# A change to a kernel

A Trainium2 kernel in raw Bass. Each change is traced through the code before it is run; then its result is given, and at the end why.

## The inputs

From the reference program:

~~~python
kernel_name = 'mk_flamingo_gated_d2_seqx_r2_3e72f8'
~~~

The reference program's inputs, by name, type and shape:

~~~text
x: float32 [2, 2048, 512]
ctx_1024: float32 [2, 154, 512]
mask_BxSxS2_ik0: int32 [2, 2048, 154]
g_xattn: float32 [2]
g_ffn: float32 [2]
L0_xattn_wq_w: float32 [512, 512]
L0_xattn_wk_w: float32 [512, 512]
L0_xattn_wv_w: float32 [512, 512]
L0_xattn_dense_w: float32 [512, 512]
L0_xattn_wq_b: float32 [512]
L0_xattn_wk_b: float32 [512]
L0_xattn_wv_b: float32 [512]
L0_xattn_dense_b: float32 [512]
L0_ffn_W1: float32 [512, 2048]
L0_ffn_b1: float32 [2048]
L0_ffn_W2: float32 [2048, 512]
L0_ffn_b2: float32 [512]
L1_xattn_Wq: float32 [512, 512]
L1_xattn_bq: float32 [512]
L1_xattn_Wk: float32 [512, 512]
L1_xattn_bk: float32 [512]
L1_xattn_Wv: float32 [512, 512]
L1_xattn_bv: float32 [512]
L1_xattn_qn_scale: float32 [512]
L1_xattn_qn_bias: float32 [512]
L1_xattn_kn_scale: float32 [512]
L1_xattn_kn_bias: float32 [512]
L1_xattn_vn_scale: float32 [512]
L1_xattn_vn_bias: float32 [512]
L1_xattn_Wo: float32 [512, 512]
L1_xattn_bo: float32 [512]
L1_ffn_w1: float32 [512, 2048]
L1_ffn_b1: float32 [2048]
L1_ffn_w2: float32 [2048, 512]
L1_ffn_b2: float32 [512]
~~~

## The kernel

This version passes the check below. Parts that the changes do not touch are left out, as marked.

~~~python
import concourse.bass as bass
from concourse import mybir
from concourse.alu_op_type import AluOpType as ALU
from contextlib import ExitStack
from dataclasses import dataclass
import numpy as np
DT = mybir.dt
F32, F32R, BF16, F16, I32 = DT.float32, DT.float32r, DT.bfloat16, DT.float16, DT.int32
ACT = mybir.ActivationFunctionType
AX = mybir.AxisListType
B, S, D = 2, 2048, 512
KEYS, HEADS, DH = 154, 16, 32
INNER = 2048
P = 128
KT = D // P
MT = INNER // P
GH = P // DH
CHUNK = 512
QT = CHUNK // P
CPB = S // CHUNK
NCH = B * CPB
TAIL = KEYS - P
SLOT = 32
KPAD = P + SLOT
BIG = float(2.0 ** 100)
LN_EPS, HEAD_LN_EPS = 1e-5, 1e-6
ROUND_256 = float(1.5 * 2 ** 15)
ROUND_4 = float(1.5 * 2 ** 21)
HALF_STEP = 0.125
ROUND_IN = ROUND_256 + HALF_STEP
TO_GRID = ROUND_4 - ROUND_IN - HALF_STEP
ONE = 1
ONES_COL = 31
def hi_lo_matmul(nc, out, lhs, rhs, first, last):
    passes = ((0, 0), (0, 1), (1, 0))
    for n, (a, b) in enumerate(passes):
        done = nc.tensor.matmul(out, lhs[a], rhs[b], start=first and n == 0,
                                stop=last and n == len(passes) - 1)
    return done
@dataclass
# ... lines 41 to 48 left out
class Named:
    def __init__(self, nc, ctx, prefix):
        self.nc, self.ctx, self.prefix, self.sems = nc, ctx, prefix, []
        ctx.callback(self.end)
    def start_at_one(self):
        for i, sem in enumerate(self.sems):
            (self.nc.gpsimd, self.nc.sync, self.nc.vector, self.nc.scalar)[i % 4].sem_inc(sem, ONE)
        self.nc.all_engine_barrier()
    def end(self):
        self.nc.clear_and_free_semaphores(self.sems)
        self.nc.all_engine_barrier()
    def sb(self, name, shape, dt=F32):
        return self.ctx.enter_context(self.nc.sbuf_tensor(f"{self.prefix}_{name}", shape, dt))
    def ps(self, name, shape, dt=F32):
        return self.ctx.enter_context(self.nc.psum_tensor(f"{self.prefix}_{name}", shape, dt))
    def sem(self, name):
        self.sems.append(self.nc.alloc_semaphore(f"{self.prefix}_{name}"))
        return self.sems[-1]
# ... lines 67 to 72 left out
        def _(sp):
            sp.dma_start(ident[:, :], ident_dram).then_inc(loaded, 16)
            sp.dma_start(gates[:, :], gates_dram).then_inc(loaded, 16)
        @block.scalar
        def _(act):
            act.wait_ge(loaded, 32)
            nc.scalar.activation(gates[:, :], gates[:, :], ACT.Tanh).then_inc(cast, 1)
            nc.scalar.activation(ident_bf[:, :], ident[:, :], ACT.Copy).then_inc(cast, 1)
# ... lines 81 to 250 left out
def attention_phase(nc, pre, w, ident, ident_bf, gate, norm, masked, wq, wd, keys, src, dst):
    with ExitStack() as ctx:
# ... lines 253 to 263 left out
        QB = 1 if norm else 2
# ... lines 265 to 271 left out
        RB = 2
# ... lines 273 to 313 left out
        NS = HEADS + KT
        NM = KT * QT
# ... lines 316 to 321 left out
            def load(it):
                if it:
                    sp.wait_ge(xT_ps, KT * it)
                sp.dma_start(x_in[:, :, :], src_v[it]).then_inc(x_loaded, 16)
            def load_masks(it):
                if it:
                    sp.wait_ge(mask_done, it)
                    sp.wait_ge(maskT_done, it)
                sp.dma_start(mask_in[:, :, :], w["mask"][it].rearrange("q p k -> p q k"))\
                    .then_inc(mask_loaded, 16)
                sp.dma_start(maskT_in[:, :, :], w["maskT"][it]).then_inc(mask_loaded, 16)
            def load_residual(it):
                if it:
                    sp.wait_ge(stored, 16 * it)
                sp.dma_start(xg[:, :, :], src_v[it]).then_inc(xg_loaded, 16)
            def store(it):
                sp.wait_ge(y_done, QT * it + QT)
                sp.dma_start(dst_v[it], xg[:, :, :]).then_inc(stored, 16)
# ... lines 340 to 356 left out
                if it + 2 < NCH:
                    load(it + 2)
                    if masked:
                        load_masks(it + 2)
                if it:
                    store(it - 1)
                    load_residual(it)
            store(last)
            sp.wait_ge(stored, 16 * NCH)
        @block.gpsimd
        def _(pool):
            nc.gpsimd.memset(minus_half[:, :], -0.5).then_inc(zeroed, 1)
            nc.gpsimd.memset(eps[:, 0:QT], LN_EPS).then_inc(zeroed, 1)
            nc.gpsimd.memset(eps[:, QT:2 * QT], HEAD_LN_EPS).then_inc(zeroed, 1)
            nc.gpsimd.memset(maxes[:, :, :], 0.0).then_inc(zeroed, 1)
            pool.wait_ge(zeroed, 4)
            nc.gpsimd.memset(maxes[:, :, ONES_COL:ONES_COL + 1], -1.0).then_inc(ones_set, 1)
            def rstd_of(it, mv_done, eps_done, done, m, r, e):
                pool.wait_ge(mv_done, QT * it + QT)
                nc.gpsimd.tensor_tensor(r[:, :], m[:, :, 1], e, ALU.add).then_inc(eps_done, 1)
                pool.wait_ge(eps_done, it + 1)
                nc.gpsimd.tensor_tensor(r[:, :], r[:, :], minus_half[:, :], ALU.pow)\
                    .then_inc(done, 1)
            def x_rstd_of(it):
                rstd_of(it, x_mv, x_eps, x_rstd, mv, rstd, eps[:, 0:QT])
            def q_rstd_of(it):
                rstd_of(it, q_agg, q_eps, q_rs, q_mv, q_rstd, eps[:, QT:2 * QT])
            def add_gate_bias(it):
                pool.wait_ge(xg_loaded, 16 * it + 16)
                nc.gpsimd.tensor_tensor(xg[:, :, :], xg[:, :, :],
                                        gate_bias[:, :].unsqueeze(1).broadcast_to([P, QT, D]),
                                        ALU.add).then_inc(xg_done, 1)
            def widen(it, ts):
                pool.wait_ge(recip_done, it + 1)
                for t in ts:
                    if KT * it + t >= RB:
                        pool.wait_ge(rT_ps, KT * it + t - RB + 1)
                    nc.gpsimd.tensor_copy(
                        r_wide[:, t % RB, :, :].rearrange("p q (j d) -> p (q j) d", j=GH),
                        rs[:, t, :, :].rearrange("p q j -> p (q j)").unsqueeze(2)
                        .broadcast_to([P, QT * GH, DH])).then_inc(widened, 1)
            x_rstd_of(0)
            pool.wait_ge(consts_in, n_consts)
            nc.gpsimd.tensor_scalar(gate_bias[:, :], gate_bias[:, :], gate, None, ALU.mult)\
                .then_inc(gate_bias_done, 1)
            if norm:
                q_rstd_of(0)
            x_rstd_of(1)
            pool.wait_ge(gate_bias_done, 1)
            for it in range(NCH):
                if it:
                    widen(it - 1, range(RB))
                    add_gate_bias(it - 1)
                if norm and it < last:
                    q_rstd_of(it + 1)
                if it + 2 < NCH:
                    x_rstd_of(it + 2)
                if it:
                    widen(it - 1, range(RB, KT))
            widen(last, range(KT))
            add_gate_bias(last)
        @block.scalar
        def _(act):
            act.wait_ge(consts_in, n_consts)
            for h in range(2):
                nc.scalar.activation(pick[:, h * KT:(h + 1) * KT, :],
                                     p_main[:, 0, h, :].rearrange("p (t c) -> p t c", c=P), ACT.Copy)\
                    .then_inc(pick_done, 1)
            act.wait_ge(pick_done, 2)
            def xT_front(it, ks):
                for k in ks:
                    act.wait_ge(xT_ps, KT * it + k + 1)
                    nc.scalar.activation(xT[0][:, k, :], bank[k % 2][:, :], ACT.Copy)\
                        .then_inc(xT_hi, 1)
            def q_front(it, ts):
                for t in ts:
                    act.wait_ge(q_ps, KT * it + t + 1)
                    nc.scalar.activation(qT[it % QB][0][:, t, :], bank[t % 2][:, :], ACT.Identity,
                                         bias=q_col[:, 1, t:t + 1]).then_inc(q_hi, 1)
            def q_front_norm(it):
                for t in range(KT):
                    act.wait_ge(qT_ps, KT * it + t + 1)
                    if KT * it + t >= 2:
                        act.wait_ge(q_lo, KT * it + t - 1)
                    nc.scalar.activation(q_full[:, t % 2, :], bank[t % 2][:, :], ACT.Identity,
                                         scale=q_col[:, 0, t:t + 1], bias=q_col[:, 1, t:t + 1])\
                        .then_inc(q_filled, 1)
                    act.wait_ge(q_filled, KT * it + t + 1)
                    nc.scalar.activation(qT[0][0][:, t, :], q_full[:, t % 2, :], ACT.Copy)\
                        .then_inc(q_hi, 1)
            def neg_front(it):
                act.wait_ge(neg_ps, it + 1)
                nc.scalar.activation(negT[:, :], sums[:, :], ACT.Copy, scale=-1.0)\
                    .then_inc(neg_done, 1)
            def exps_tail(it):
                for t in range(KT):
                    act.wait_ge(score_ps, NS * it + t + 1)
                    if it:
                        act.wait_ge(p_used, KT * (it - 1) + t + 1)
                    nc.scalar.activation(p_tail[:, t, :], score[:, t, :], ACT.Exp).then_inc(exp_done, 1)
            def exps_main(it, t):
                if KT * it + t >= 2:
                    act.wait_ge(p_used, KT * it + t - 1)
                for j in range(GH):
                    act.wait_ge(score_ps, NS * it + KT + GH * t + j + 1)
                    nc.scalar.activation(p_main[:, t % 2, j, :], score[:, j, :], ACT.Exp)\
                        .then_inc(exp_done, 1)
            def c_evict(it, t):
                act.wait_ge(c_ps, KT * it + t + 1)
                if it >= 2:
                    act.wait_ge(cT_lo, KT * (it - 2) + t + 1)
                nc.scalar.activation(c_sb[:, it % 2, t, :], values[:, :], ACT.Copy).then_inc(c_out, 1)
            def s_evict(it):
                act.wait_ge(p_used, KT * it + KT)
                if it:
                    act.wait_ge(sT_ps, it)
                nc.scalar.activation(s_sb[:, :], sums[:, :], ACT.Copy).then_inc(s_out, 1)
            def cT_back(it, ts):
                for t in ts:
                    act.wait_ge(c_normed, KT * it + t + 1)
                    nc.scalar.activation(cT[0][:, t, :], c_sb[:, it % 2, t, :], ACT.Copy)\
                        .then_inc(cT_hi, 1)
            xT_front(0, range(KT))
            if norm:
                q_front_norm(0)
            else:
                q_front(0, range(KT))
            for it in range(NCH):
                more = it < last
                if more:
                    xT_front(it + 1, (0, 1))
                neg_front(it)
                if more:
                    xT_front(it + 1, (2, 3))
                exps_tail(it)
                exps_main(it, 0)
                if more and not norm:
                    q_front(it + 1, (0, 1))
                exps_main(it, 1)
                c_evict(it, 0)
                if more and not norm:
                    q_front(it + 1, (2, 3))
                exps_main(it, 2)
                c_evict(it, 1)
                exps_main(it, 3)
                if it:
                    cT_back(it - 1, (0, 1))
                c_evict(it, 2)
                if more and norm:
                    q_front_norm(it + 1)
                if it:
                    cT_back(it - 1, (2, 3))
                c_evict(it, 3)
                s_evict(it)
            cT_back(last, range(KT))
        @block.vector
        def _(dve):
            def norm_stats(it):
                dve.wait_ge(x_loaded, 16 * it + 16)
                for q in range(QT):
                    nc.vector.bn_stats(stats[:, q, :], x_in[:, q, :]).then_inc(x_stats, 1)
                dve.wait_ge(x_stats, QT * it + QT)
                nc.vector.memset(hold[:, :], 0.0)
                for q in range(QT):
                    nc.vector.bn_aggr(mv[:, q, :], stats[:, q, :]).then_inc(x_mv, 1)
            def norm_apply(it):
                dve.wait_ge(x_rstd, it + 1)
                for q in range(QT):
                    nc.vector.tensor_scalar(x_in[:, q, :], x_in[:, q, :], mv[:, q, 0:1],
                                            rstd[:, q:q + 1], ALU.subtract, ALU.mult)\
                        .then_inc(x_norm, 1)
            def mask_front(it):
                dve.wait_ge(mask_loaded, 32 * it + 32)
                if it:
                    dve.wait_ge(max_ps, NM * it)
                nc.vector.tensor_scalar(mask_add[:, :, :], mask_in[:, :, :], 0, -BIG,
                                        ALU.is_equal, ALU.mult).then_inc(mask_done, 1)
            def maskT_front(it):
                if it:
                    dve.wait_ge(score_ps, NS * it)
                nc.vector.tensor_scalar(maskT_add[:, :, :], maskT_in[:, :, :], 0, -BIG,
                                        ALU.is_equal, ALU.mult).then_inc(maskT_done, 1)
            def xT_front(it):
                for k in range(KT):
                    dve.wait_ge(xT_hi, KT * it + k + 1)
                    nc.vector.tensor_tensor(xT[1][:, k, :], bank[k % 2][:, :],
                                            xT[0][:, k, :].bitcast(F32), ALU.subtract)\
                        .then_inc(xT_lo, 1)
            def q_front(it, ts):
                for t in ts:
                    hi, lo = qT[it % QB]
                    dve.wait_ge(q_hi, KT * it + t + 1)
                    nc.vector.scalar_tensor_tensor(lo[:, t, :], bank[t % 2][:, :],
                                                   q_col[:, 1, t:t + 1],
                                                   hi[:, t, :].bitcast(F32), ALU.add,
                                                   ALU.subtract).then_inc(q_lo, 1)
            def q_rows_front(it, qs):
                for q in qs:
                    dve.wait_ge(q_ps, QT * it + q + 1)
                    nc.vector.tensor_tensor(qn[:, q, :], bank[q % 2][:, :], q_rows[:, :], ALU.add)\
                        .then_inc(q_row, 1)
                    dve.wait_ge(q_row, QT * it + q + 1)
                    nc.vector.bn_stats(q_stats[:, q, :], qn[:, q, :]).then_inc(q_st, 1)
            def q_norm_stats(it):
                dve.wait_ge(q_st, QT * it + QT)
                nc.vector.memset(hold[:, :], 0.0)
                for q in range(QT):
                    nc.vector.bn_aggr(q_mv[:, q, :], q_stats[:, q, :]).then_inc(q_agg, 1)
            def q_norm_apply(it):
                dve.wait_ge(q_rs, it + 1)
                for q in range(QT):
                    nc.vector.tensor_scalar(qn[:, q, :], qn[:, q, :], q_mv[:, q, 0:1],
                                            q_rstd[:, q:q + 1], ALU.subtract, ALU.mult)\
                        .then_inc(q_norm, 1)
            def qT_front(it):
                for t in range(KT):
                    dve.wait_ge(q_hi, KT * it + t + 1)
                    nc.vector.tensor_tensor(qT[0][1][:, t, :], q_full[:, t % 2, :],
                                            qT[0][0][:, t, :].bitcast(F32), ALU.subtract)\
                        .then_inc(q_lo, 1)
            def max_of(it, m):
                t, q = m // QT, m % QT
                dve.wait_ge(max_ps, NM * it + m + 1)
                heads = score[:, 2 * (m % 2):2 * (m % 2) + 2, 0:2 * KEYS]\
                    .rearrange("p a (h k) -> p a h k", h=2)
                to = maxes[:, q, :].rearrange("p (j c) -> p j c", c=DH)[:, :, t]
                nc.vector.tensor_reduce(to, heads, AX.X, ALU.max).then_inc(max_done, 1)
            def c_back(it, ts):
                for t in ts:
                    u = KT * it + t
                    c = c_sb[:, it % 2, t, :]
                    dve.wait_ge(rT_ps, u + 1)
                    nc.vector.tensor_tensor(c, c, bank[t % 2][:, :], ALU.mult).then_inc(c_normed, 1)
                    if t != ts[0]:
                        lo_of(it, t - 1)
                lo_of(it, ts[-1])
            def lo_of(it, t):
                dve.wait_ge(cT_hi, KT * it + t + 1)
                nc.vector.tensor_tensor(cT[1][:, t, :], c_sb[:, it % 2, t, :],
                                        cT[0][:, t, :].bitcast(F32), ALU.subtract).then_inc(cT_lo, 1)
            def recip_of(it):
                dve.wait_ge(sT_ps, it + 1)
                s = sums[:, 0:QT * HEADS].rearrange("p (q t j) -> p q t j", q=QT, t=KT)
                nc.vector.reciprocal(rs[:, :, :, :].rearrange("p t q j -> p q t j"), s)\
                    .then_inc(recip_done, 1)
            def y_back(it, q):
                if q == 0:
                    dve.wait_ge(xg_done, it + 1)
                dve.wait_ge(y_ps, QT * it + q + 1)
                nc.vector.scalar_tensor_tensor(xg[:, q, :], bank[q % 2][:, :], gate, xg[:, q, :],
                                               ALU.mult, ALU.add).then_inc(y_done, 1)
            dve.wait_ge(zeroed, 4)
            norm_stats(0)
            norm_apply(0)
            dve.wait_ge(consts_in, n_consts)
            xT_front(0)
            if norm:
                q_rows_front(0, range(QT))
                q_norm_stats(0)
                q_norm_apply(0)
            else:
                q_front(0, range(KT))
            norm_stats(1)
            if masked:
                mask_front(0)
                maskT_front(0)
            if norm:
                qT_front(0)
            norm_apply(1)
            dve.wait_ge(ones_set, 1)
            for m in range(NM):
                max_of(0, m)
            for it in range(NCH):
                more, ahead = it < last, it + 2 < NCH
                if more:
                    xT_front(it + 1)
                if it:
                    recip_of(it - 1)
                if more:
                    for half in ((0, 1), (2, 3)):
                        if norm:
                            q_rows_front(it + 1, half)
                        else:
                            q_front(it + 1, half)
                        if ahead and not norm and half[0] == 0:
                            norm_stats(it + 2)
                    if norm:
                        q_norm_stats(it + 1)
                if ahead and norm:
                    norm_stats(it + 2)
                if more and norm:
                    q_norm_apply(it + 1)
                if more and masked:
                    mask_front(it + 1)
                if ahead:
                    norm_apply(it + 2)
                if it:
                    c_back(it - 1, (0, 1))
                if more and norm:
                    qT_front(it + 1)
                if it:
                    c_back(it - 1, (2, 3))
                for m in range(NM):
                    if more:
                        max_of(it + 1, m)
                    if m == 3 and more and masked:
                        maskT_front(it + 1)
                    if it and m in (7, 11):
                        y_back(it - 1, m // 4 - 1)
                if it:
                    y_back(it - 1, 2)
                    y_back(it - 1, 3)
            recip_of(last)
            c_back(last, range(KT))
            for q in range(QT):
                y_back(last, q)
        @block.tensor
        def _(pe):
            q_free = q_filled if norm else q_lo
            def xT_front(it, ks):
                if ks[0] == 0:
                    pe.wait_ge(x_norm, QT * it + QT)
                for k in ks:
                    if k >= 2:
                        pe.wait_ge(xT_lo, KT * it + k - 1)
                    elif it >= 3:
                        pe.wait_ge(y_done, QT * (it - 3) + 3 + k)
                    elif it:
                        pe.wait_ge(q_free, KT * (it - 1) + 3 + k)
                    for q in range(QT):
                        done = nc.tensor.transpose(bank[k % 2][:, q * P:(q + 1) * P],
                                                   x_in[:, q, k * P:(k + 1) * P], ident[:, :])
                    done.then_inc(xT_ps, 1)
            def q_front(it, ts):
                pe.wait_ge(xT_lo, KT * it + KT)
                for t in ts:
                    if t >= 2:
                        pe.wait_ge(q_row if norm else q_lo, KT * it + t - 1)
                    for k in range(KT):
                        if norm:
                            lhs = [x[:, k, t * P:(t + 1) * P] for x in xT]
                            rhs = [x[:, k * D:(k + 1) * D] for x in wq]
                        else:
                            lhs = [x[:, k * D + t * P:k * D + (t + 1) * P] for x in wq]
                            rhs = [x[:, k, :] for x in xT]
                        done = hi_lo_matmul(nc, bank[t % 2][:, :], lhs, rhs, k == 0, k == KT - 1)
                    done.then_inc(q_ps, 1)
            def qT_front(it):
                pe.wait_ge(q_norm, QT * it + QT)
                for t in range(KT):
                    if t >= 2:
                        pe.wait_ge(q_filled, KT * it + t - 1)
                    elif it >= 2:
                        pe.wait_ge(c_normed, KT * (it - 2) + t + 1)
                    for q in range(QT):
                        done = nc.tensor.transpose(bank[t % 2][:, q * P:(q + 1) * P],
                                                   qn[:, q, t * P:(t + 1) * P], ident[:, :])
                    done.then_inc(qT_ps, 1)
            def max_of(it, m):
                t, q, b = m // QT, m % QT, it // CPB
                if m == 0 and masked:
                    pe.wait_ge(mask_done, it + 1)
                if q == 0:
                    pe.wait_ge(q_hi, KT * it + t + 1)
                if m >= 2:
                    pe.wait_ge(max_done, NM * it + m - 1)
                elif it:
                    pe.wait_ge(exp_done, NS * it)
                for a in range(2):
                    to = score[:, 2 * (m % 2) + a, 0:2 * KEYS].rearrange("p (h k) -> p h k", h=2)
                    if masked:
                        nc.tensor.matmul(to, ident_bf[:, :], mask_add[:, q, :].unsqueeze(1)
                                         .broadcast_to([P, 2, KEYS]), start=True, stop=False)
                    done = nc.tensor.matmul(to, qT[it % QB][0][:, t, q * P:(q + 1) * P],
                                            keys.bd[:, b, t, 2 * a:2 * a + 2, :],
                                            start=not masked, stop=True)
                done.then_inc(max_ps, 1)
            def neg_front(it):
                pe.wait_ge(max_done, NM * it + NM)
                if it:
                    pe.wait_ge(s_out, it)
                for q in range(QT):
                    done = nc.tensor.transpose(sums[:, q * P:(q + 1) * P], maxes[:, q, :], ident[:, :])
                done.then_inc(neg_ps, 1)
            def scores_tail(it):
                b = it // CPB
                hi, lo = qT[it % QB]
                pe.wait_ge(q_lo, KT * it + KT)
                if masked:
                    pe.wait_ge(maskT_done, it + 1)
                for t in range(KT):
                    if masked:
                        nc.tensor.matmul(score[:, t, :], ident_bf[:, :], maskT_add[:, 1, :],
                                         start=True, stop=False)
                    kt = [x[:, b, t].rearrange("p j k -> p (j k)") for x in (keys.tail_hi, keys.tail_lo)]
                    hi_lo_matmul(nc, score[:, t, :], kt, [hi[:, t, :], lo[:, t, :]], not masked, False)
            def scores_tail_max(it):
                pe.wait_ge(neg_done, it + 1)
                for t in range(KT):
                    nc.tensor.matmul(score[:, t, :], pick[:, KT + t, :], negT[:, :], start=False,
                                     stop=True).then_inc(score_ps, 1)
            def scores_main(it, t):
                b = it // CPB
                rows = [slice(DH * j, DH * (j + 1)) for j in range(GH)]
                q2 = qT[it % QB]
                k2 = (keys.hi, keys.lo)
                if masked:
                    for j in range(GH):
                        pe.wait_ge(exp_done, NS * it + GH * t + j + 1)
                        nc.tensor.matmul(score[:, j, :], ident_bf[:, :], maskT_add[:, 0, :],
                                         start=True, stop=False)
                for i, (a, c) in enumerate(((0, 0), (0, 1), (1, 0))):
                    for j in range(GH):
                        if i == 0 and not masked:
                            pe.wait_ge(exp_done, NS * it + GH * t + j + 1)
                        nc.tensor.matmul(score[:, j, :], k2[a][rows[j], b, t, 0:P], q2[c][rows[j], t, :],
                                         start=i == 0 and not masked, stop=False)
                for j in range(GH):
                    nc.tensor.matmul(score[:, j, :], pick[rows[j], t, :], negT[rows[j], :],
                                     start=False, stop=True).then_inc(score_ps, 1)
            def values_of(it, t):
                b = it // CPB
                for part in range(3):
                    values_part(it, b, t, part)
            def values_part(it, b, t, part):
                if part == 0:
                    pe.wait_ge(exp_done, NS * it + KT + GH * (t + 1))
                    if KT * it + t:
                        pe.wait_ge(c_out, KT * it + t)
                    nc.tensor.matmul(values[:, :], keys.v_tail[:, b, t, :], p_tail[:, t, :],
                                     start=True, stop=False, skip_group_check=True)
                if part == 1:
                    for j in range(GH):
                        head = GH * t + j
                        done = nc.tensor.matmul(values[DH * j:DH * (j + 1), :],
                                                keys.v_main[:, b, DH * head:DH * (head + 1)],
                                                p_main[:, t % 2, j, :], start=False, stop=True,
                                                skip_group_check=True)
                    done.then_inc(c_ps, 1)
                if part == 2:
                    if t == 0 and it:
                        pe.wait_ge(recip_done, it)
                    for j in range(GH):
                        done = nc.tensor.matmul(sums[DH * j:DH * (j + 1), :], e_main[:, t, :],
                                                p_main[:, t % 2, j, :], start=t == 0,
                                                stop=t == KT - 1, skip_group_check=True)
                    if t == 0:
                        for g in range(KT):
                            done = nc.tensor.matmul(sums[DH * g:DH * (g + 1), :], e_tail[:, :],
                                                    p_tail[:, g, :], start=False, stop=False,
                                                    skip_group_check=True)
                    done.then_inc(p_used, 1)
            def sums_front(it):
                pe.wait_ge(s_out, it + 1)
                if it < last:
                    pe.wait_ge(neg_done, it + 2)
                for q in range(QT):
                    done = nc.tensor.matmul(sums[:, q * HEADS:(q + 1) * HEADS],
                                            s_sb[:, q * P:(q + 1) * P], gather[:, :],
                                            start=True, stop=True)
                done.then_inc(sT_ps, 1)
            def recips(it, ts):
                for t in ts:
                    pe.wait_ge(widened, KT * it + t + 1)
                    if t < 2 and it + 2 < NCH:
                        pe.wait_ge(q_row if norm else q_lo, KT * (it + 2) + t + 3)
                    elif t < 2 and it:
                        pe.wait_ge(y_done, QT * (it - 1) + 3 + t)
                    elif norm and it + 2 < NCH:
                        pe.wait_ge(q_filled, KT * (it + 2) + t + 1)
                    else:
                        pe.wait_ge(c_normed, KT * it + t - 1)
                    for q in range(QT):
                        done = nc.tensor.transpose(bank[t % 2][:, q * P:(q + 1) * P],
                                                   r_wide[:, t % RB, q, :],
                                                   ident[:, :])
                    done.then_inc(rT_ps, 1)
            def y_back(it, i):
                q, k = i // KT, i % KT
                if i == 0:
                    pe.wait_ge(cT_lo, KT * it + KT)
                if k == 0 and q >= 2:
                    pe.wait_ge(y_done, QT * it + q - 1)
                done = hi_lo_matmul(nc, bank[q % 2][:, :], [x[:, k, q * P:(q + 1) * P] for x in cT],
                                    [x[:, k * D:(k + 1) * D] for x in wd], k == 0, k == KT - 1)
                if k == KT - 1:
                    done.then_inc(y_ps, 1)
            pe.wait_ge(pick_done, 2)
            xT_front(0, range(KT))
            q_front(0, range(KT))
            if norm:
                qT_front(0)
            for m in range(NM):
                max_of(0, m)
            for it in range(NCH):
                more = it < last
                if more:
                    xT_front(it + 1, (0, 1))
                neg_front(it)
                scores_tail(it)
                if more:
                    xT_front(it + 1, (2, 3))
                scores_tail_max(it)
                scores_main(it, 0)
                if it:
                    sums_front(it - 1)
                if more:
                    q_front(it + 1, (0, 1))
                scores_main(it, 1)
                values_of(it, 0)
                if more:
                    q_front(it + 1, (2, 3))
                scores_main(it, 2)
                values_of(it, 1)
                scores_main(it, 3)
                if it:
                    recips(it - 1, (0, 1))
                values_of(it, 2)
                if more and norm:
                    qT_front(it + 1)
                if it:
                    recips(it - 1, (2, 3))
                for m in range(NM):
                    if more:
                        max_of(it + 1, m)
                    if m == 1:
                        values_of(it, 3)
                    if it and m >= 2:
                        y_back(it - 1, m - 2)
                if it:
                    y_back(it - 1, 14)
                    y_back(it - 1, 15)
            sums_front(last)
            recips(last, range(KT))
            for i in range(KT * QT):
                y_back(last, i)
def ffn_phase(nc, pre, w, ident, gate, quantised, src, dst):
    with ExitStack() as ctx:
        n = Named(nc, ctx, pre + "ffn")
        w1 = [n.sb(f"w1_{x}", [P, MT, KT * P], F32R) for x in ("hi", "lo")]
        w2 = [n.sb(f"w2_{x}", [P, MT, D], F32R) for x in ("hi", "lo")]
        stage = n.sb("stage", [P, 2, D])
        x_in = n.sb("x_in", [P, QT, D])
        xg = n.sb("xg", [P, QT, D])
        xT = [n.sb(f"xT_{x}", [P, KT, CHUNK], F32R) for x in ("hi", "lo")]
        LAG, HB, AB = 3, 4, 3
        h = [n.sb(f"h_{x}", [P, HB, CHUNK], F32R) for x in ("hi", "lo")]
        b1 = n.sb("b1", [P, MT])
        out_bias = n.sb("out_bias", [P, D])
        stats, mv, rstd = n.sb("stats", [P, QT, 6]), n.sb("mv", [P, QT, 2]), n.sb("rstd", [P, QT])
        minus_half, eps = n.sb("minus_half", [P, QT]), n.sb("eps", [P, 2 * QT])
        hold = n.sb("hold", [P, 1])
        full = n.sb("full", [P, 2, CHUNK])
        if quantised:
            grid = n.sb("grid", [P, 2, CHUNK])
            at_grid = n.sb("at_grid", [P, AB, CHUNK])
            at_next = n.sb("at_next", [P, 2, CHUNK])
            grid_bias = n.sb("grid_bias", [P, 5])
        acc = [n.ps(f"acc{i}", [P, 512]) for i in range(QT)]
        hid = [n.ps(f"hid{i}", [P, 512]) for i in range(2)]
        tr = [n.ps(f"tr{i}", [P, 512]) for i in range(2)]
        small_in, w1_in, w2_in = n.sem("small_in"), n.sem("w1_in"), n.sem("w2_in")
        w_hi, w_lo = n.sem("w_hi"), n.sem("w_lo")
        x_loaded, half_set, bias_done = n.sem("x_loaded"), n.sem("half_set"), n.sem("bias_done")
        xg_loaded = n.sem("xg_loaded")
        x_stats, x_mv, x_eps, x_rstd, x_norm = (n.sem(s) for s in
                                                ("x_stats", "x_mv", "x_eps", "x_rstd", "x_norm"))
        xT_ps, xT_hi, xT_lo = n.sem("xT_ps"), n.sem("xT_hi"), n.sem("xT_lo")
        h_ps, h_full, h_hi, h_lo = (n.sem(s) for s in ("h_ps", "h_full", "h_hi", "h_lo"))
        gridded, ends, slope, dist, lerp, added, rounded = (n.sem(s) for s in (
            "gridded", "ends", "slope", "dist", "lerp", "added", "rounded"))
        h_used = n.sem("h_used")
        y_bias, y_round, y_done = n.sem("y_bias"), n.sem("y_round"), n.sem("y_done")
        xg_done, stored = n.sem("xg_done"), n.sem("stored")
        n.start_at_one()
        block = ctx.enter_context(nc.Block())
        src_v = src.rearrange("(c q p) n -> c p q n", q=QT, p=P)
        dst_v = dst.rearrange("(c q p) n -> c p q n", q=QT, p=P)
        w1_v = w["w1"].rearrange("(k p) (m c) -> m p k c", p=P, c=P)
        w2_v = w["w2"].rearrange("(m p) n -> m p n", p=P)
        def chunks(eng, front, body, back):
            front(0)
            with eng.Fori(0, NCH - 1) as it:
                body(it)
            back(NCH - 1)
        @block.sync
        def _(sp):
            def load(it):
                sp.wait_ge(xT_ps, ONE + KT * it)
                sp.dma_start(x_in[:, :, :], src_v[bass.ds(it, 1)].rearrange("c p q n -> p (c q) n"))\
                    .then_inc(x_loaded, 16)
            def load_residual(it):
                sp.wait_ge(stored, ONE + 16 * it)
                sp.dma_start(xg[:, :, :], src_v[bass.ds(it, 1)].rearrange("c p q n -> p (c q) n"))\
                    .then_inc(xg_loaded, 16)
            def store(it):
                sp.wait_ge(y_done, ONE + QT * it + QT)
                sp.dma_start(dst_v[bass.ds(it, 1)].rearrange("c p q n -> p (c q) n"), xg[:, :, :])\
                    .then_inc(stored, 16)
# ... lines 956 to 958 left out
            def w1_tile(m):
                sp.dma_start(stage[:, 0, :].rearrange("p (k c) -> p k c", k=KT),
                             w1_v[bass.ds(m, 1)].rearrange("m p k c -> p (m k) c"))\
                    .then_inc(w1_in, 16)
            def w2_tile(m):
                sp.dma_start(stage[:, 1, :], w2_v[bass.ds(m, 1)].rearrange("m p n -> p (m n)"))\
                    .then_inc(w2_in, 16)
            def weights(tiles):
                with sp.Fori(*tiles) as m:
                    sp.wait_ge(w_lo, ONE + 2 * m - 1)
                    w1_tile(m)
                    sp.wait_ge(w_lo, ONE + 2 * m)
                    w2_tile(m)
# ... lines 972 to 986 left out
        def _(pool):
# ... lines 988 to 997 left out
            def front(it):
                pool.wait_ge(x_mv, ONE + QT * it + QT)
                nc.gpsimd.tensor_tensor(rstd[:, :], mv[:, :, 1], eps[:, 0:QT], ALU.add)\
                    .then_inc(x_eps, 1)
                pool.wait_ge(x_eps, ONE + it + 1)
                nc.gpsimd.tensor_tensor(rstd[:, :], rstd[:, :], minus_half[:, :], ALU.pow)\
                    .then_inc(x_rstd, 1)
            def weights_lo(m):
                for i, wt in enumerate((w1, w2)):
                    pool.wait_ge(w_hi, ONE + 2 * m + i + 1)
                    nc.gpsimd.tensor_tensor(wt[1][:, m, :], stage[:, i, :],
                                            wt[0][:, m, :].bitcast(F32), ALU.subtract)\
                        .then_inc(w_lo, 1)
            def residual(it):
                pool.wait_ge(xg_loaded, ONE + 16 * it + 16)
                nc.gpsimd.tensor_tensor(xg[:, :, :], xg[:, :, :],
                                        out_bias[:, :].unsqueeze(1).broadcast_to([P, QT, D]),
                                        ALU.add).then_inc(xg_done, 1)
            def slope_of(it, m):
                pool.wait_ge(ends, ONE + 2 * (MT * it + m + 1))
                nc.gpsimd.tensor_tensor(at_next[:, m % 2, :], at_next[:, m % 2, :],
                                        at_grid[:, m % AB, :], ALU.subtract).then_inc(slope, 1)
            def hidden(it, first=False, between=lambda m: None):
                for m in range(MT):
                    if first and m + 1 < MT:
                        weights_lo(m + 1)
                    if quantised:
                        slope_of(it, m)
                    between(m)
            if not quantised:
                nc.gpsimd.tensor_scalar(out_bias[:, :], out_bias[:, :], gate, None, ALU.mult)\
                    .then_inc(bias_done, 1)
                pool.wait_ge(bias_done, ONE + 1)
            front(0)
            weights_lo(0)
            if not quantised:
                residual(0)
            hidden(0, first=True, between=lambda m: front(1) if m == 8 else None)
# ... lines 1036 to 1045 left out
        def _(act):
# ... lines 1047 to 1049 left out
            def front(it):
                for k in range(KT):
                    act.wait_ge(xT_ps, ONE + KT * it + k + 1)
                    nc.scalar.activation(xT[0][:, k, :], tr[k % 2][:, :], ACT.Copy)\
                        .then_inc(xT_hi, 1)
            def relu_hi(it, m):
                u = MT * it + m
                act.wait_ge(h_ps, ONE + u + 1)
                act.wait_ge(h_lo, ONE + (u - 1 if m >= 2 else MT * it))
                nc.scalar.activation(full[:, m % 2, :], hid[m % 2][:, :], ACT.Relu,
                                     bias=b1[:, m:m + 1]).then_inc(h_full, 1)
                act.wait_ge(h_full, ONE + u + 1)
                act.wait_ge(h_used, ONE + (u - HB + 1 if m >= HB else MT * it))
                nc.scalar.activation(h[0][:, m % HB, :], full[:, m % 2, :], ACT.Copy)\
                    .then_inc(h_hi, 1)
# ... lines 1065 to 1077 left out
            def rounded_hi(it, m):
                u = MT * it + m
                act.wait_ge(added, ONE + u + 1)
                nc.scalar.activation(at_grid[:, m % AB, :], at_grid[:, m % AB, :], ACT.Identity,
                                     bias=grid_bias[:, 3:4]).then_inc(rounded, 1)
                act.wait_ge(rounded, ONE + u + 1)
                act.wait_ge(h_used, ONE + (u - HB + 1 if m >= HB else MT * it))
                nc.scalar.activation(h[0][:, m % HB, :], at_grid[:, m % AB, :], ACT.Identity,
                                     bias=grid_bias[:, 4:5]).then_inc(h_hi, 1)
            def weights_hi(m):
                for i, (wt, ready) in enumerate(((w1, w1_in), (w2, w2_in))):
                    act.wait_ge(ready, ONE + 16 * (m + 1))
                    nc.scalar.activation(wt[0][:, m, :], stage[:, i, :], ACT.Copy)\
                        .then_inc(w_hi, 1)
            def back(it, first=False):
                for m in range(MT + 1 if quantised else MT):
                    if first and m + 1 < MT:
                        weights_hi(m + 1)
                    if not quantised:
                        relu_hi(it, m)
                        continue
                    if m < MT:
                        gelu_ends(it, m)
                    if m >= 1:
                        rounded_hi(it, m - 1)
# ... lines 1103 to 1111 left out
        def _(dve):
            dve.wait_ge(small_in, ONE + 32)
            def norm_front(it):
                dve.wait_ge(x_loaded, ONE + 16 * it + 16)
                for q in range(QT):
                    nc.vector.bn_stats(stats[:, q, :], x_in[:, q, :]).then_inc(x_stats, 1)
                dve.wait_ge(x_stats, ONE + QT * it + QT)
                nc.vector.memset(hold[:, :], 0.0)
                for q in range(QT):
                    nc.vector.bn_aggr(mv[:, q, :], stats[:, q, :]).then_inc(x_mv, 1)
            def norm_apply(it):
                dve.wait_ge(x_rstd, ONE + it + 1)
                for q in range(QT):
                    nc.vector.tensor_scalar(x_in[:, q, :], x_in[:, q, :], mv[:, q, 0:1],
                                            rstd[:, q:q + 1], ALU.subtract, ALU.mult)\
                        .then_inc(x_norm, 1)
            def xT_front(it, ks):
                for k in ks:
                    dve.wait_ge(xT_hi, ONE + KT * it + k + 1)
                    nc.vector.tensor_tensor(xT[1][:, k, :], tr[k % 2][:, :],
                                            xT[0][:, k, :].bitcast(F32), ALU.subtract)\
                        .then_inc(xT_lo, 1)
            def relu_lo(it, m):
                dve.wait_ge(h_hi, ONE + MT * it + m + 1)
                nc.vector.tensor_tensor(h[1][:, m % HB, :], full[:, m % 2, :],
                                        h[0][:, m % HB, :].bitcast(F32), ALU.subtract)\
                    .then_inc(h_lo, 1)
            def round_hidden(it, m):
                dve.wait_ge(h_ps, ONE + MT * it + m + 1)
                dve.wait_ge(lerp, ONE + (MT * it + (m - 1 if m >= 2 else 0)))
                if m < 2:
                    dve.wait_ge(y_done, ONE + QT * it)
                nc.vector.tensor_scalar(full[:, m % 2, :], hid[m % 2][:, :], b1[:, m:m + 1],
                                        ROUND_IN, ALU.add, ALU.add).then_inc(h_full, 1)
# ... lines 1146 to 1161 left out
            def rounded_lo(it, m):
                dve.wait_ge(h_hi, ONE + MT * it + m + 1)
                nc.vector.scalar_tensor_tensor(h[1][:, m % HB, :], at_grid[:, m % AB, :], -ROUND_256,
                                               h[0][:, m % HB, :].bitcast(F32), ALU.add,
                                               ALU.subtract).then_inc(h_lo, 1)
            def y_of(it):
# ... lines 1168 to 1171 left out
                for q in range(QT):
                    i = QT * it + q
                    dve.wait_ge(h_used, ONE + MT * it + MT)
                    if not quantised:
                        nc.vector.scalar_tensor_tensor(xg[:, q, :], acc[q][:, :], gate, xg[:, q, :],
                                                       ALU.mult, ALU.add).then_inc(y_done, 1)
# ... lines 1178 to 1191 left out
            def hidden(it, last):
                for m in range(MT + (2 if quantised else 1)):
                    if quantised:
                        if m < MT:
                            round_hidden(it, m)
                        if m == MT + 1 and not last:
                            xT_front(it + 1, (0, 1))
                        if 1 <= m <= MT:
# ... lines 1200 to 1202 left out
                    else:
                        if m == MT - 1 and not last:
                            xT_front(it + 1, (0, 1))
                        if m < MT:
                            relu_lo(it, m)
                    if not last:
                        if m == 7:
                            norm_front(it + 1)
                        if m == 10:
                            norm_apply(it + 1)
                if not last:
                    xT_front(it + 1, (2, 3))
                y_of(it)
            def front(it):
                norm_front(it)
                norm_apply(it)
                xT_front(it, range(KT))
            chunks(dve, front, lambda it: hidden(it, False), lambda it: hidden(it, True))
        @block.tensor
        def _(pe):
            def front(it, ks):
                if ks[0] == 0:
                    pe.wait_ge(x_norm, ONE + QT * it + QT)
                for k in ks:
                    pe.wait_ge(xT_lo, ONE + (KT * it + (k - 1 if k >= 2 else 0)))
                    for q in range(QT):
                        done = nc.tensor.transpose(tr[k % 2][:, q * P:(q + 1) * P],
                                                   x_in[:, q, k * P:(k + 1) * P], ident[:, :])
                    done.then_inc(xT_ps, 1)
            def first_product(it, m):
                u = MT * it + m
                pe.wait_ge(w_lo, ONE + 2 * m + 2)
                pe.wait_ge(h_full, ONE + (u - 1 if m >= 2 else MT * it))
                for k in range(KT):
                    done = hi_lo_matmul(nc, hid[m % 2][:, :],
                                        [x[:, m, k * P:(k + 1) * P] for x in w1],
                                        [x[:, k, :] for x in xT], k == 0, k == KT - 1)
                done.then_inc(h_ps, 1)
            def second_product(it, m):
                pe.wait_ge(h_lo, ONE + MT * it + m + 1)
                if m == 0:
                    pe.wait_ge(y_done if not quantised else y_bias, ONE + QT * it)
                for q in range(QT):
                    done = hi_lo_matmul(nc, acc[q][:, :],
                                        [x[:, m % HB, q * P:(q + 1) * P] for x in h],
                                        [x[:, m, :] for x in w2], m == 0, m == MT - 1)
                done.then_inc(h_used, 1)
            def back(it, last=True):
                pe.wait_ge(xT_lo, ONE + KT * it + KT)
                for m in range(MT + LAG):
                    if m < MT:
                        first_product(it, m)
                    if m == MT and not last:
                        front(it + 1, (0, 1))
                    if m == MT + 1 and not last:
                        front(it + 1, (2, 3))
                    if m >= LAG:
                        second_product(it, m - LAG)
            chunks(pe, lambda it: front(it, range(KT)), lambda it: back(it, False), back)
def flamingo_kernel(nc, d, out):
    with ExitStack() as ctx:
        sb = lambda name, shape, dt=F32: ctx.enter_context(nc.sbuf_tensor(name, shape, dt))
        ident, ident_bf = sb("ident", [P, P]), sb("ident_bf", [P, P], BF16)
        gates = sb("gates", [P, 4])
        streams = [nc.dram_tensor(f"stream{i}", [B * S, D], F32).ap() for i in range(3)]
        constants_phase(nc, ident, ident_bf, gates, d["ident"], d["gates"])
        stream = d["x"]
        for layer in range(2):
# ... lines 1271 to 1274 left out
            with ExitStack() as att:
                asb = lambda name, shape, dt: att.enter_context(nc.sbuf_tensor(pre + name, shape, dt))
# ... lines 1277 to 1290 left out
def kernel(**inputs):
# ... lines 1292 to 1350 left out
    aps = {k: nc.dram_tensor(f"in_{k}", v.shape, mybir.dt.from_np(v.dtype), kind="ExternalInput").ap()
           for k, v in d.items()}
    out = nc.dram_tensor("out", [B * S, D], F32, kind="ExternalOutput").ap()
# ... lines 1354 to 1357 left out
~~~

## The check

Each version is built for the chip and then run in the instruction-level simulator with its race detector on. The run must end, and the outputs must be finite and agree with the reference within bounds. A version can fail by a data race, a semaphore race, a deadlock, NaN or inf, wrong values, a read of memory that it has not written, or a refusal by the build. The simulator fills memory that was never written with NaN and refuses most reads of bytes that still belong to an earlier tile.

## Change 1, to the kernel above

~~~diff
--- before.py
+++ after.py
@@ -433,8 +433,8 @@
                     act.wait_ge(q_ps, KT * it + t + 1)
                     nc.scalar.activation(qT[it % QB][0][:, t, :], bank[t % 2][:, :], ACT.Identity,
                                          bias=q_col[:, 1, t:t + 1]).then_inc(q_hi, 1)
-            def q_front_norm(it):
-                for t in range(KT):
+            def q_front_norm(it, ts):
+                for t in ts:
                     act.wait_ge(qT_ps, KT * it + t + 1)
                     if KT * it + t >= 2:
                         act.wait_ge(q_lo, KT * it + t - 1)
@@ -478,7 +478,7 @@
                         .then_inc(cT_hi, 1)
             xT_front(0, range(KT))
             if norm:
-                q_front_norm(0)
+                q_front_norm(0, range(KT))
             else:
                 q_front(0, range(KT))
             for it in range(NCH):
@@ -489,9 +489,11 @@
                 if more:
                     xT_front(it + 1, (2, 3))
                 exps_tail(it)
+                if more and not norm:
+                    q_front(it + 1, (0,))
                 exps_main(it, 0)
                 if more and not norm:
-                    q_front(it + 1, (0, 1))
+                    q_front(it + 1, (1,))
                 exps_main(it, 1)
                 c_evict(it, 0)
                 if more and not norm:
@@ -501,9 +503,11 @@
                 exps_main(it, 3)
                 if it:
                     cT_back(it - 1, (0, 1))
+                if more and norm:
+                    q_front_norm(it + 1, (0, 1))
                 c_evict(it, 2)
                 if more and norm:
-                    q_front_norm(it + 1)
+                    q_front_norm(it + 1, (2, 3))
                 if it:
                     cT_back(it - 1, (2, 3))
                 c_evict(it, 3)
@@ -661,10 +665,9 @@
                         max_of(it + 1, m)
                     if m == 3 and more and masked:
                         maskT_front(it + 1)
-                    if it and m in (7, 11):
-                        y_back(it - 1, m // 4 - 1)
-                if it:
-                    y_back(it - 1, 2)
+                    if it and m in (7, 11, 14):
+                        y_back(it - 1, m // 4 - (m < 14))
+                if it:
                     y_back(it - 1, 3)
             recip_of(last)
             c_back(last, range(KT))
@@ -701,9 +704,9 @@
                             rhs = [x[:, k, :] for x in xT]
                         done = hi_lo_matmul(nc, bank[t % 2][:, :], lhs, rhs, k == 0, k == KT - 1)
                     done.then_inc(q_ps, 1)
-            def qT_front(it):
+            def qT_front(it, ts):
                 pe.wait_ge(q_norm, QT * it + QT)
-                for t in range(KT):
+                for t in ts:
                     if t >= 2:
                         pe.wait_ge(q_filled, KT * it + t - 1)
                     elif it >= 2:
@@ -845,7 +848,7 @@
             xT_front(0, range(KT))
             q_front(0, range(KT))
             if norm:
-                qT_front(0)
+                qT_front(0, range(KT))
             for m in range(NM):
                 max_of(0, m)
             for it in range(NCH):
@@ -857,11 +860,13 @@
                 if more:
                     xT_front(it + 1, (2, 3))
                 scores_tail_max(it)
-                scores_main(it, 0)
                 if it:
                     sums_front(it - 1)
                 if more:
-                    q_front(it + 1, (0, 1))
+                    q_front(it + 1, (0,))
+                scores_main(it, 0)
+                if more:
+                    q_front(it + 1, (1,))
                 scores_main(it, 1)
                 values_of(it, 0)
                 if more:
@@ -871,9 +876,11 @@
                 scores_main(it, 3)
                 if it:
                     recips(it - 1, (0, 1))
+                if more and norm:
+                    qT_front(it + 1, (0, 1))
                 values_of(it, 2)
                 if more and norm:
-                    qT_front(it + 1)
+                    qT_front(it + 1, (2, 3))
                 if it:
                     recips(it - 1, (2, 3))
                 for m in range(NM):
~~~

### Trace

**Step 1. The diff, hunk by hunk.**
- ACT `q_front_norm(it, ts)`: takes a subset of t. Touches `bank[t % 2]`, `q_full`, `qT[0][0]`, `q_filled`, `q_hi`.
- ACT prologue: passes `range(KT)`.
- ACT loop, not norm: `q_front(it + 1, (0,))` now comes before `exps_main(it, 0)`, and `(1,)` after it.
- ACT loop, norm: `q_front_norm(it + 1, (0, 1))` before `c_evict(it, 2)`, `(2, 3)` after.
- DVE loop: `y_back` calls at m in (7, 11, 14) with index `m // 4 - (m < 14)`; the later `y_back(it - 1, 2)` is removed. Touches `xg`, `bank[q % 2]`, `y_ps`, `y_done`.
- PE `qT_front(it, ts)`: takes a subset; the prologue passes `range(KT)`.
- PE loop: `sums_front(it - 1)` and `q_front(it + 1, (0,))` before `scores_main(it, 0)`, `(1,)` after.
- PE loop, norm: `qT_front` halves placed around `values_of(it, 2)`.

**Step 2. `q_front_norm` halves on ACT.** For it + 1 = 1, t = 0 waits `qT_ps` 5 and `q_lo` 3; t = 1 waits `q_lo` 4. Both `q_lo` values come from the previous chunk. t = 2 waits `qT_ps` 7 and `q_lo` 5, the first increment of DVE `qT_front(1)`. Does DVE reach that? Its `c_back(it - 1, (0, 1))` needs `cT_hi` from `cT_back(it - 1, (0, 1))`, which ACT issues before the first norm half. The chain moves. The prologue call is equivalent to the old one.

**Step 3. Is `qT` overwritten early?** With norm, QB = 1. PE issues `qT_front(it + 1, (0, 1))` after `scores_main(it, 3)`, the last reader of `qT` for chunk it. The Trainium skill, on TensorE, states that matmuls start and complete in program order, so `qT_ps` implies those reads ended. ACT writes only after `qT_ps`, and DVE only after `q_hi`. Without norm, QB = 2; slot (it + 1) % 2 was last read in iteration it - 1, before the PE instructions that raise `q_ps`. No conflict.

**Step 4. Banks with the split `qT_front`.** At it = 1 the argument is 2: t = 0 waits `c_normed` 1 and t = 1 waits 2, which release the two banks written by `recips(0, (0, 1))`. t = 2 and 3 wait `q_filled` 9 and 10, the ACT reads of those banks. Then `recips(0, (2, 3))` waits `q_filled` 11 and 12. At it = 0, `qT_front(1)` skips the `c_normed` branch, but `q_norm` 8 covers the earlier bank reads by `q_row`. The `c_normed` producers do not depend on `values_of(it, 2)`, now behind them: DVE reaches `c_back` through `q_norm_apply`, `mask_front` and `norm_apply`, fed by Pool and by PE work already issued. No cycle.

**Step 5. `sums_front(it - 1)` earlier.** It waits `s_out` it and `neg_done` it + 1. At it = 1 these are 1 and 2. ACT `s_evict(0)` ran in the previous iteration and `neg_front(1)` precedes `exps_tail(1)`; `scores_tail_max(1)` already needed `neg_done` 2. `values_part` part 2 at t = 0 still waits `recip_done` it before overwriting `sums`. At it = 7 (NCH = 8), `sums_front(6)` waits `s_out` 7 and `neg_done` 8, both attainable. Closed.

**Step 6. `q_front(it + 1, (0,))` earlier.** It waits `xT_lo` KT·(it + 1) + 4, so all ACT and DVE reads of both transpose banks are over. ACT has issued `xT_front(it + 1, (2, 3))` before `exps_tail`, and DVE starts its iteration with `xT_front(it + 1)`. PE then runs `scores_main(it, 0)`, whose `exp_done` values 1 to 4 above NS·it come from `exps_tail`, issued ahead of ACT `q_front`. t = 1 uses the other bank, and t = 2 waits one `q_lo` or `q_row` of the new chunk. ACT and PE have matching orders.

**Step 7. DVE `y_back` index.** What does `m // 4 - (m < 14)` give?
- m = 7: 1 - 1 = 0.
- m = 11: 2 - 1 = 1.
- m = 14: 14 // 4 = 3, `(m < 14)` is False, so 3 - 0 = 3.

After the loop `y_back(it - 1, 3)` is called again. The sequence is q = 0, 1, 3, 3, and q = 2 is absent. The final loop `for q in range(QT)` serves only chunk `last`; chunks 0 to 6 get the faulty sequence.

**Step 8. Does it hang?** At it = 1, m = 14, DVE waits `y_ps` 4, raised by PE `y_back(0, 15)` after its m loop. PE first needs `max_of(2, 15)`, which waits `max_done` NM·2 + 14; DVE has completed or issued m = 0..14, enough. PE i = 8 waits `y_done` 1 and i = 12 waits `y_done` 2, both given by q = 0 and 1. So `y_ps` reaches 4 and DVE proceeds. The second call waits the same `y_ps` 4, and `y_done` still reaches 4 per chunk. `store(0)` waits 4 and is released. Later bank waits on `y_done` 3 and 4 are also met: 4 comes after the second read of bank 1. No hang.

**Step 9. The two accesses to `xg[:, 3, :]`.** Each call is `scalar_tensor_tensor(xg[:, q, :], bank[q % 2][:, :], gate, xg[:, q, :], ...)`: it reads and writes `xg[:, 3, :]`. The second reads what the first wrote. Between them no wait on `y_done` stands; only `y_ps` 4, already met. At it = 1, `max_of(2, 15)` intervenes, and its `max_ps` wait is on a PE instruction that needs only `max_done` of m ≤ 13, so it does not order the first `y_back` either. At it = 7 `more` is false and the two are adjacent. The Trainium skill on VectorE says that the DRAIN does not make a same-engine read-after-write safe without a semaphore. It reports that one intervening DVE operation removed the effect on silicon; that would help chunks 0 to 5, but not chunk 6 at it = 7. An unordered read after write therefore exists.

**Step 10. Values.** Independently, rows of q = 2 in chunks 0 to 6 keep only residual plus gate bias, and rows of q = 3 receive the gated product twice. These would be finite wrong values, seen only at the final comparison.

**Step 11. Weighing.** The reordering on PE and ACT holds. The index expression yields 3 instead of 2. Its first consequence during the run is two DVE updates of `xg[:, 3, :]` with no completion wait between them, which the race detector should report before outputs are compared. If the detector accepts in-order DVE accesses, wrong values follow with certainty. The forecast is a data race, with wrong values as runner-up.

Verdict before the run: it fails with a data race (chance of passing: 2 in 100).

### Result

The version failed with a data race.

~~~text
RaceCondition: Single-core race (core 0)
READ(l0_att_xg) without proper synchronization with prior op WRITE(l0_att_xg) which is DVE instruction #170, but this READ is only synchronized with DVE instructions through #168.
Prior Instruction I-1495 : DVE TensorScalarPtr wait:S[l0_att_y_ps]>=4 out=[dt.float32@l0_att_xg_set+1536:[[2048, 128], [1, 512]]] in=[dt.float32@l0_att_bank1_set:[[512, 128], [1, 512]], dt.float32@gates_set:[[4, 128], [1, 1]], dt.float32@l0_att_xg_set+1536:[[2048, 128], [1, 512]]] op0=AluOpType.mult reverse0=False op1=AluOpType.add reverse1=False apply_transpose=False is_tensor_scalar_addr=False is_scalar_tensor_tensor=True is_tensor_tensor_scan=False negate_second_output=False  update:S[l0_att_y_done]++1
Current Instruction I-1499 : DVE TensorScalarPtr wait:S[l0_att_y_ps]>=4 out=[dt.float32@l0_att_xg_set+1536:[[2048, 128], [1, 512]]] in=[dt.float32@l0_att_bank1_set:[[512, 128], [1, 512]], dt.float32@gates_set:[[4, 128], [1, 1]], dt.float32@l0_att_xg_set+1536:[[2048, 128], [1, 512]]] op0=AluOpType.mult reverse0=False op1=AluOpType.add reverse1=False apply_transpose=False is_tensor_scalar_addr=False is_scalar_tensor_tensor=True is_tensor_tensor_scan=False negate_second_output=False  update:S[l0_att_y_done]++1
~~~

## Trying a fix

Steps 7 and 9 found this: I-1495 and I-1499 both start at `l0_att_xg_set+1536`, which is 3 * 512, so both are q = 3, and both wait for `l0_att_y_ps` 4. The read in I-1499 is covered only through DVE #168, not the write #170.

~~~diff
--- before.py
+++ after.py
@@ -667,5 +667,5 @@
                         maskT_front(it + 1)
                     if it and m in (7, 11, 14):
-                        y_back(it - 1, m // 4 - (m < 14))
+                        y_back(it - 1, m // 4 - 1)
                 if it:
                     y_back(it - 1, 3)
~~~

The index now gives 0, 1, 2 for m = 7, 11, 14, and the later call gives 3, so each slice of `xg` is updated once. At m = 14 the vector engine waits for the third `y_ps` of the chunk, raised by `y_back(it - 1, 11)` at m = 13 on PE, whose own waits are already served. The split `q_front` and `qT_front` orders also match across engines. The remaining risk is a second race that the first one hid, which looks small. Chance of passing: 94 in 100.

The patched version passed the check.

The run confirms that `m // 4 - 1` cures the fault: each slice of `xg` is updated once per chunk, and the outputs agree with the reference in the simulator (the patched version was not run on a chip). It adds no wait and gives up no part of the change, since the update of q = 2 stays at m = 14. The split `q_front` and `qT_front` passed only together with the rest.

## Why change 1 failed

The deciding rule comes from the message and from the Trainium skill's VectorE page: a read after write on the Vector engine, with no explicit drain between, needs a semaphore wait. Before the change, q = 2 and q = 3 were separate calls on disjoint slices, so none was needed.

On a chip the index harms the result (not run): in chunks 0 to 6, q = 2 lacks its product and q = 3 gets it twice. Whether the full-tile reread would also see stale bytes is not settled by that page's measurements, which took a scalar operand and a tile's tail.

The trace in hindsight. Steps 7 and 9 decided it and hold: step 7 by evaluating the expression at m = 14, step 9 by turning the repeated slice into an unordered read. Step 9's remark that `max_of(2, 15)` rests only on `max_done` of m ≤ 13 fits the gap that the message reports. The result settles the doubt in step 11: the detector does not accept these two in-order DVE accesses to `xg[:, 3, :]` with neither a wait nor an explicit drain between them. The wrong values of step 10 come from the same index; no run shows them, because the race ended the failing run first. The pass of the patched version supports steps 2 to 6 in the simulator, since the reordering on PE and ACT remained.

To carry over. When separate calls are folded into a loop with a computed index, evaluate the index at every trip and check that each slice is updated exactly once. A repeated in-place update on the Vector engine is also a read after write, so some semaphore wait or an explicit drain before the second update must cover the completion of the first.
